# A change to a kernel

A Trainium2 kernel in raw Bass. Each change is traced through the code before it is run; then its result is given, and at the end why.

## The inputs

From the reference program:

~~~python
kernel_name = 'mk_decoder_postln_d1_seqx_r8_d5aff5'
~~~

The reference program's inputs, by name, type and shape:

~~~text
x: float32 [64, 64, 256]
ctx_2048: float32 [64, 64, 256]
mask_1xSxS2_ff0: float32 [1, 64, 64]
L0_attn_qkv: float32 [256, 768]
L0_attn_o_proj: float32 [256, 256]
L0_attn_gamma: float32 [256]
L0_attn_beta: float32 [256]
L0_xattn_Wq: float32 [256, 2048]
L0_xattn_bq: float32 [2048]
L0_xattn_Wk: float32 [256, 512]
L0_xattn_bk: float32 [512]
L0_xattn_Wv: float32 [256, 512]
L0_xattn_bv: float32 [512]
L0_xattn_Wo: float32 [2048, 256]
L0_xattn_qn_w: float32 [128]
L0_xattn_kn_w: float32 [128]
L0_ffn_gate_w: float32 [64, 256]
L0_ffn_gu_w: float32 [64, 128, 256]
L0_ffn_dp_w: float32 [64, 256, 64]
L0_ffn_sh_gate_w: float32 [64, 256]
L0_ffn_sh_up_w: float32 [64, 256]
L0_ffn_sh_down_w: float32 [256, 64]
L0_ffn_sh_gate1_w: float32 [1, 256]
~~~

## The kernel

This version passes the check below. Parts that the changes do not touch are left out, as marked.

~~~python
from collections import namedtuple
from contextlib import ExitStack
import concourse.bass as bass
from concourse import mybir
F32 = mybir.dt.float32
F32R = mybir.dt.float32r
BF16 = mybir.dt.bfloat16
I32 = mybir.dt.int32
U32 = mybir.dt.uint32
ALU = mybir.AluOpType
ACT = mybir.ActivationFunctionType
AX = mybir.AxisListType
P = 128
B, S, D = 64, 64, 256
C = D // P
N = B * S
TILES = N // P
HEADS, KV, HD = 16, 4, 128
PAIRS = HEADS // 2
# ... lines 20 to 27 stand in the diff
SLOT8, TOK, GATE = D, D + TOP_K, D + TOP_K + 1
REGION = 3072
MIDDLE = 15
# ... lines 31 to 39 left out
LN_EPS, RMS_EPS = 1e-5, 1e-6
# ... lines 41 to 43 left out
HI, LO = 0, 1
PASSES = ((HI, HI), (LO, HI), (HI, LO))
def decoder(nc, x, ctx, mask, qkv, o_proj, gamma, beta, wq, bq, wk, bk, wv, bv, wo, qn_w, kn_w, router, gate_up,
# ... lines 47 to 56 left out
    count = kept.enter_context(nc.sbuf_tensor("count", [P, EXPERTS], F32))
    jump = kept.enter_context(nc.sbuf_tensor("jump", [P, EXPERTS], F32))
    w8 = kept.enter_context(nc.sbuf_tensor("w8", [P, TILES, TOP_K], F32))
    attention = {name: nc.alloc_semaphore(name) for name in ATTENTION_SIGNALS}
    attention_phase(nc, attention, x, ctx, mask, qkv, o_proj, gamma, beta, wq, bq, wk, bk, wv, bv, wo, qn_w, kn_w,
# ... lines 62 to 72 left out
Tile = namedtuple("Tile", "n slot uses")
def wait_alone(eng, signal, count, held):
    eng.wait_ge(signal, count)
# ... lines 76 to 87 stand in the diff
qt_copied scored cross_masked cross_max cross_shifted cross_exp cross_sum cross_recip cross_probs cross_pt
cross_pt_copied cross_out ot_hi ot_lo cross_proj h2_done h2_stats h2_moments h2_var h2_rstd x2_normed x2_transposed
x2t_copied routed logits_copied top8 top_removed top_mask top_bias route_exp shared_exp route_kept route_sum
# ... lines 91 to 94 left out
""".split()
def attention_phase(nc, sig, x, ctx, mask, qkv, o_proj, gamma, beta, wq, bq, wk, bk, wv, bv, wo, qn_w, kn_w, router,
                    x1_d, slot_d, row_d, meta_d, count, jump):
# ... lines 98 to 104 stand in the diff
        o_w = sb("o_w", [P, C, D])
        router_w = sb("router_w", [P, C, EXPERTS + 1])
        stage_b = sb("stage_b", [P, HEADS * D])
# ... lines 108 to 113 left out
        identity = sb("identity", [P, P])
# ... lines 115 to 119 left out
        x_res = sb("x_res", [P, D])
# ... lines 121 to 123 left out
        x_rs = sb("x_rs", [P, 1])
        x_hat = sb("x_hat", [P, D])
        x_g = sb("x_g", [P, D])
# ... lines 127 to 143 stand in the diff
        h1_ve = sb("h1_ve", [P, 1])
        h1_rs = sb("h1_rs", [P, 1])
        x1 = sb("x1", [P, D])
        x1t = [sb(f"x1t{n}", [P, C, P], F32R) for n in (HI, LO)]
        ctx_in = sb("ctx_in", [P, C, P])
        x1_res = sb("x1_res", [P, D])
        ctxt = [sb(f"ctxt{n}", [P, C, P], F32R) for n in (HI, LO)]
# ... lines 151 to 158 left out
        q_work = sb("q_work", [P, 2 * QW])
        q2 = q_work[:, 0:QW].rearrange("p (h d) -> p h d", d=HD)
        q2s = q_work[:, QW:2 * QW].rearrange("p (h d) -> p h d", d=HD)
# ... lines 162 to 170 left out
        o2t = [sb(f"o2t{n}", [P, HEADS, P], F32R) for n in (HI, LO)]
# ... lines 172 to 178 left out
        x2t = sb("x2t", [P, C, P])
# ... lines 180 to 184 left out
        before = sb("before", [P, P], BF16)
# ... lines 186 to 203 left out
        bank_a, bank_b, bank_c, bank_d, bank_e = bank("bank_a", 2), bank("bank_b", 1), bank("bank_c", 2), \
            bank("bank_d", 2), bank("bank_e", 1)
        def split3(w):
            return w.rearrange("(c p) n -> p c n", p=P)
        def at(tile, stage, *which):
            if tile is not None:
                stage(tile.n, *which)
        def at_slot(tile, stage, *which):
            if tile is not None:
# ... lines 213 to 220 stand in the diff
        def pipeline(eng, step, until=TILES, ahead=None, middle=None):
            def peeled(i):
                step(*(Tile(i - k, (i - k) % 2, (i - k) // 2) if 0 <= i - k < TILES else None
# ... lines 224 to 228 left out
            def looped(low, high):
                with eng.Fori(low // 2, high // 2) as two:
# ... lines 231 to 242 left out
        def _(sp):
# ... lines 244 to 249 left out
            def load_x_residual(t):
                sp.wait_ge(sig["h1_done"], t)
                sp.dma_start(x_res[:, :], x[bass.ts(t, P), :]).then_inc(sig["x_res_loaded"], 16)
# ... lines 253 to 271 left out
            def more(t):
                return t is not None and not (isinstance(t, int) and t + 1 >= TILES)
# ... lines 274 to 284 left out
            for part, source in ((gamma_b, gamma), (beta_b, beta)):
                sp.dma_start(part[:, :], source.partition_broadcast(P)).then_inc(sig["norm_loaded"], 16)
            sp.dma_start(q_work[:, 0:C * 3 * D].rearrange("p (c n) -> p c n", c=C), split3(qkv))\
              .then_inc(sig["qkv_loaded"], 16)
            kv_stage = stage_b[:, 0:C * 2 * KW].rearrange("p (c n) -> p c n", c=C)
# ... lines 290 to 296 stand in the diff
                    k = min(8, n - first)
                    sp.dma_start(pages[:, first:first + k, :], zeros[:, :].unsqueeze(1).to_broadcast([P, k, XW]))\
                      .then_inc(sig["slots_cleared"], 16)
            def ahead(i):
                if i == 1:
                    sp.wait_ge(sig["wkv_lo"], 1)
                    sp.dma_start(stage_b[:, :].rearrange("p (h n) -> p h n", h=HEADS),
                                 wo.rearrange("(h p) n -> p h n", p=P)).then_inc(sig["wo_loaded"], 16)
# ... lines 305 to 314 left out
        def _(pool):
# ... lines 316 to 320 left out
            nc.gpsimd.memset(p1t[:, :], 1.0).then_inc(sig["order_made"], 1)
# ... lines 322 to 334 left out
            nc.gpsimd.affine_select(out=p1t[:, :], in_=p1t[:, :], compare_op=ALU.is_ge, fill=0.0,
                                    base=-1, pattern=[[1, P]], channel_multiplier=-1).then_inc(sig["order_made"], 1)
            pool.wait_ge(sig["order_made"], 2)
            nc.gpsimd.tensor_copy(before[:, :], p1t[:, :]).then_inc(sig["tables_made"], 1)
            nc.gpsimd.memset(identity[:, :], 0.0).then_inc(sig["identity_zeroed"], 1)
            nc.gpsimd.memset(causal[:, :], 0.0).then_inc(sig["causal_zeroed"], 1)
            pool.wait_ge(sig["identity_zeroed"], 1)
            nc.gpsimd.affine_select(out=identity[:, :], in_=identity[:, :], compare_op=ALU.not_equal, fill=1.0,
# ... lines 343 to 351 left out
            pool.wait_ge(sig["norm_loaded"], 32)
# ... lines 353 to 358 left out
            def power(done, out_, base, width, start, n1):
                pool.wait_ge(sig[start], n1)
# ... lines 361 to 367 left out
            def scale_x(t):
                pool.wait_ge(sig["x_hat"], t + 1)
                nc.gpsimd.tensor_tensor(x_g[:, :], x_hat[:, :], gamma_b[:, :], ALU.mult).then_inc(sig["x_scaled"], 1)
                pool.wait_ge(sig["x_scaled"], t + 1)
                nc.gpsimd.tensor_tensor(x_n[:, :], x_g[:, :], beta_b[:, :], ALU.add).then_inc(sig["x_normed"], 1)
# ... lines 373 to 377 left out
            def square_keys(t):
                pool.wait_ge(sig["k_biased"], t + 1)
                nc.gpsimd.tensor_tensor(k2s[:, :, :], k2[:, :, :], k2[:, :, :], ALU.mult).then_inc(sig["k_squared"], 1)
            def scale_queries(t):
                pool.wait_ge(sig["q_rstd"], 2 * t + 2)
                nc.gpsimd.tensor_tensor(q2s[:, half:, :], q2[:, half:, :],
                                        q2_rs[:, half:].unsqueeze(2).to_broadcast([P, half, HD]),
                                        ALU.mult).then_inc(sig["q_normed_b"], 1)
            def scale_keys(t):
                pool.wait_ge(sig["k_rstd"], t + 1)
                nc.gpsimd.tensor_tensor(k2s[:, :, :], k2[:, :, :], k2_rs[:, :].unsqueeze(2).to_broadcast([P, KV, HD]),
                                        ALU.mult).then_inc(sig["k_normed"], 1)
            def bias_values(t):
                if isinstance(t, int) and t == 0:
                    pool.wait_ge(sig["small_loaded"], 16 * SMALL)
                pool.wait_ge(sig["v2_copied"], t + 1)
                pool.wait_ge(sig["cross_out"], 2 * t)
                nc.gpsimd.tensor_tensor(flat(v2[:, :, :]), v2_new[:, :], bkv_b[:, KW:2 * KW], ALU.add)\
                    .then_inc(sig["v2_biased"], 1)
            def scatter(tile, k):
                t, slot, uses = tile
                if k == 0:
                    if isinstance(t, int) and t == 0:
# ... lines 401 to 428 left out
        def _(pe):
            def transpose_in(target, source):
                for c in range(C):
                    last = nc.tensor.transpose(target[:, c * P:(c + 1) * P], source[:, c * P:(c + 1) * P],
                                               identity[:, :])
                return last
            def product(target, left, right):
                for n, (a, b) in enumerate(PASSES):
                    for c in range(C):
                        last = nc.tensor.matmul(target, left[a][:, c, :], right(b, c), start=(n == 0 and c == 0),
                                                stop=(n == len(PASSES) - 1 and c == C - 1))
                return last
            def x_transpose(t):
                pe.wait_ge(sig["x_normed"], t + 1)
                pe.wait_ge(sig["qkt_copied"], t)
                transpose_in(bank_a[:, 0, :], x_n).then_inc(sig["xn_transposed"], 1)
            def self_project(t):
# ... lines 446 to 485 stand in the diff
            def query_project(t, g):
                if isinstance(t, int) and t == 0 and g == 0:
# ... lines 488 to 494 left out
                product(bank_c[:, g % 2, :], x1t, lambda b, c: wq_w[b][:, c, g * 512:(g + 1) * 512])\
                    .then_inc(sig["q_projected"], 1)
            def key_project(t):
                if isinstance(t, int) and t == 0:
# ... lines 499 to 501 left out
                product(bank_c[:, 0, :], ctxt, lambda b, c: wkv_w[b][:, c, 0:KW]).then_inc(sig["k_projected"], 1)
            def value_project(t):
                pe.wait_ge(sig["q_biased"], 4 * t + 4)
                product(bank_c[:, 1, :], ctxt, lambda b, c: wkv_w[b][:, c, KW:2 * KW]).then_inc(sig["v2_projected"], 1)
            def query_transpose(t, n):
# ... lines 507 to 512 left out
                for h in range(half):
                    last = nc.tensor.transpose(bank_c[:, h // 4, (h % 4) * P:(h % 4 + 1) * P], q2s[:, n * half + h, :],
                                               identity[:, :])
                last.then_inc(sig["q_transposed"], 1)
            def key_transpose(t):
                pe.wait_ge(sig["k_normed"], t + 1)
                if not (isinstance(t, int) and t < 2):
                    pe.wait_ge(sig["logits_copied"], t - 1)
                for g in range(KV):
                    last = nc.tensor.transpose(bank_e[:, 0, g * P:(g + 1) * P], k2s[:, g, :], identity[:, :])
                last.then_inc(sig["k_transposed"], 1)
            def cross_score(t):
                pe.wait_ge(sig["kt_copied"], t + 1)
                pe.wait_ge(sig["qt_copied"], 2 * t + 2)
                for n in range(2):
                    for p in range(PAIRS):
                        last = nc.tensor.matmul(bank_c[:, n, p * S:(p + 1) * S],
                                                q2t[:, n, 2 * p:2 * p + 2, :].rearrange("p h s -> p (h s)"),
                                                k2t[:, p // 2, n * S:(n + 1) * S], start=True, stop=True)
                    last.then_inc(sig["scored"], 1)
            def cross_probs_transpose(t):
                pe.wait_ge(sig["cross_probs"], t + 1)
                pe.wait_ge(sig["h2_done"], t)
                for p in range(PAIRS):
                    last = nc.tensor.transpose(bank_d[:, p // 4, (p % 4) * P:(p % 4 + 1) * P],
                                               s2[:, p, :, :].rearrange("p a b -> p (a b)"), identity[:, :])
                last.then_inc(sig["cross_pt"], 1)
            def cross_attend(t, m):
# ... lines 541 to 545 left out
                for g in range(2 * m, 2 * m + 2):
                    for n in range(2):
                        last = nc.tensor.matmul(bank_d[:, n, (g % 2) * 256:(g % 2 + 1) * 256],
                                                v2[n * S:(n + 1) * S, g, :], p2t[n * S:(n + 1) * S, 2 * g:2 * g + 2, :],
                                                start=True, stop=True)
                last.then_inc(sig["cross_out"], 1)
            def cross_output(t):
                if isinstance(t, int) and t == 0:
                    pe.wait_ge(sig["wo_lo"], 1)
                pe.wait_ge(sig["ot_lo"], 4 * t + 4)
                for n, (a, b) in enumerate(PASSES):
                    for h in range(HEADS):
                        last = nc.tensor.matmul(bank_d[:, 0, 0:D], o2t[a][:, h, :], wo_w[b][:, h, :],
                                                start=(n == 0 and h == 0),
                                                stop=(n == len(PASSES) - 1 and h == HEADS - 1))
                last.then_inc(sig["cross_proj"], 1)
# ... lines 562 to 566 left out
            def route_score(t):
                pe.wait_ge(sig["x2t_copied"], t + 1)
                for c in range(C):
                    last = nc.tensor.matmul(bank_e[:, 0, 0:EXPERTS + 1], x2t[:, c, :], router_w[:, c, :],
                                            start=(c == 0), stop=(c == C - 1))
                last.then_inc(sig["routed"], 1)
            def rank(t):
                if isinstance(t, int) and t == 0:
                    pe.wait_ge(sig["tables_made"], TABLES)
                pe.wait_ge(sig["top_mask"], t + 1)
                pe.wait_ge(sig["kt_copied"], min(t + 3, TILES) if isinstance(t, int) else t + 3)
# ... lines 578 to 580 left out
            def step(a, b, c, d, e, f):
                at(c, self_attend)
                at(d, query_transpose, 0)
# ... lines 584 to 590 stand in the diff
                at(b, self_score)
                at(f, rank)
# ... lines 593 to 600 left out
                at(c, query_project, 3)
                at(b, self_probs_transpose)
                at(d, cross_probs_transpose)
# ... lines 604 to 610 stand in the diff
            def copy(done, target, source, start, count):
                act.wait_ge(sig[start], count)
                nc.scalar.activation(target, source, ACT.Copy).then_inc(sig[done], 1)
            def self_exp(t):
                act.wait_ge(sig["self_bias"], t + 1)
                nc.scalar.activation(p1[:, :], s1[:, :], ACT.Exp, bias=s1_bias[:, :], scale=SELF_SCALE,
                                     accum_out=p1_sum[:, :]).then_inc(sig["self_exp"], 1)
                if isinstance(t, int) and t == 0:
                    copy("wq_hi", flat(wq_w[HI][:, :, :]), q_work[:, :], "wq_loaded", 16)
            def square_queries(t, g):
                act.wait_ge(sig["q_biased"], 4 * t + g + 1)
# ... lines 622 to 640 stand in the diff
                act.wait_ge(sig["v2_projected"], t)
                copy("ctx_hi", flat(ctxt[HI][:, :, :]), flat(ctx_in[:, :, :]), "ctx_loaded", 16 * t + 16)
            def copy_values(t):
                act.wait_ge(sig["v2_biased"], t)
                copy("v2_copied", v2_new[:, :], bank_c[:, 1, :], "v2_projected", t + 1)
            def copy_cross_probs(t):
                copy("cross_pt_copied", flat(p2t[:, :, :]), flat(bank_d[:, :, :]), "cross_pt", t + 1)
            def copy_x2(t):
                act.wait_ge(sig["routed"], t)
                copy("x2t_copied", flat(x2t[:, :, :]), bank_e[:, 0, 0:D], "x2_transposed", t + 1)
            def copy_keys(t):
                if isinstance(t, int) and t == 0:
                    act.wait_ge(sig["key_scale"], 1)
                act.wait_ge(sig["k_transposed"], t + 1)
                nc.scalar.activation(flat(k2t[:, :, :]), bank_e[:, 0, :], ACT.Copy, scale=key_scale[:, :])\
                    .then_inc(sig["kt_copied"], 1)
            def copy_queries(t, n):
                copy("qt_copied", q2t[:, :, n * half:(n + 1) * half, :].rearrange("p b h s -> p h b s"),
                     flat(bank_c[:, :, :]).rearrange("p (h b s) -> p h b s", b=2, s=S), "q_transposed", 2 * t + n + 1)
# ... lines 660 to 663 left out
            def cross_out_high(t, m):
                for n in range(2):
                    copy("ot_hi", o2t[HI][:, m * half:(m + 1) * half, n * S:(n + 1) * S],
                         bank_d[:, n, :].rearrange("p (h s) -> p h s", s=S), "cross_out", 2 * t + m + 1)
            def route_exp(t):
                act.wait_ge(sig["top_bias"], t + 1)
                nc.scalar.activation(rexp[:, :], logits[:, 0:EXPERTS], ACT.Exp, bias=top_neg[:, :])\
                    .then_inc(sig["route_exp"], 1)
                nc.scalar.activation(sh_e[:, :], logits[:, EXPERTS:EXPERTS + 1], ACT.Exp, scale=-1.0)\
# ... lines 673 to 679 stand in the diff
                at(d, copy_queries, 1)
                at(e, cross_out_high, 1)
                at(c, x1_high)
# ... lines 683 to 690 left out
                at(b, copy_self_probs)
                at(d, copy_cross_probs)
                at(c, copy_values)
# ... lines 694 to 709 stand in the diff
            pipeline(act, step, ahead=ahead)
        @block.vector
        def _(dve):
# ... lines 713 to 724 stand in the diff
                    .then_inc(sig[done], 1)
            def x_moments(t):
                dve.wait_ge(sig["x_loaded"], 16 * t + 16)
                moments(x_in, x_stat, x_mv, x_ve, "x", t + 1)
# ... lines 729 to 738 stand in the diff
                dve.wait_ge(sig["self_scored"], t + 1)
                nc.vector.tensor_tensor(s1[:, :], bank_a[:, 1, 0:P], causal[:, :], ALU.add)\
                    .then_inc(sig["self_masked"], 1)
                dve.wait_ge(sig["self_masked"], t + 1)
                nc.vector.reduce_max(s1_max[:, :], s1[:, :], AX.X).then_inc(sig["self_max"], 1)
                dve.wait_ge(sig["self_max"], t + 1)
                nc.vector.tensor_scalar_mul(s1_bias[:, :], s1_max[:, :], -SELF_SCALE).then_inc(sig["self_bias"], 1)
# ... lines 746 to 762 stand in the diff
            def x1_low(t):
                low("x1_lo", flat(x1t[LO][:, :, :]), bank_b[:, 0, 0:D], flat(x1t[HI][:, :, :]), "x1_hi", t + 1)
            def ctx_low(t):
                low("ctx_lo", flat(ctxt[LO][:, :, :]), flat(ctx_in[:, :, :]), flat(ctxt[HI][:, :, :]), "ctx_hi", t + 1)
            def bias_keys(t):
                dve.wait_ge(sig["k_projected"], t + 1)
                nc.vector.tensor_tensor(flat(k2[:, :, :]), bank_c[:, 0, :], bkv_b[:, 0:KW], ALU.add)\
                    .then_inc(sig["k_biased"], 1)
            def mean_square(squares, ss, ve, name, n1):
                nc.vector.tensor_reduce(ss, squares, AX.X, ALU.add).then_inc(sig[name + "_sumsq"], 1)
                dve.wait_ge(sig[name + "_sumsq"], n1)
                nc.vector.tensor_scalar(ve, ss, 1.0 / HD, RMS_EPS, ALU.mult, ALU.add)\
                    .then_inc(sig[name + "_var"], 1)
# ... lines 776 to 778 left out
            def query_bias(t, g):
                dve.wait_ge(sig["q_projected"], 4 * t + g + 1)
                nc.vector.tensor_tensor(q_work[:, g * 512:(g + 1) * 512], bank_c[:, g % 2, :],
                                        bq_b[:, g * 512:(g + 1) * 512], ALU.add).then_inc(sig["q_biased"], 1)
# ... lines 783 to 786 left out
            def query_norm(t):
                dve.wait_ge(sig["q_rstd"], 2 * t + 1)
                nc.vector.tensor_tensor(q2s[:, 0:half, :], q2[:, 0:half, :],
                                        q2_rs[:, 0:half].unsqueeze(2).to_broadcast([P, half, HD]), ALU.mult)\
                    .then_inc(sig["q_normed_a"], 1)
            def cross_mask(t, n):
                dve.wait_ge(sig["scored"], 2 * t + n + 1)
                nc.vector.tensor_tensor(s2[:, :, n, :], bank_c[:, n, :].rearrange("p (a e) -> p a e", e=S),
                                        mask_t[:, :].unsqueeze(1).to_broadcast([P, PAIRS, S]), ALU.add)\
# ... lines 796 to 804 left out
            def cross_sum(t):
                dve.wait_ge(sig["cross_exp"], t + 1)
                nc.vector.tensor_reduce(s2_sum[:, :], rows, AX.X, ALU.add).then_inc(sig["cross_sum"], 1)
                dve.wait_ge(sig["cross_sum"], t + 1)
                nc.vector.reciprocal(s2_rec[:, :], s2_sum[:, :]).then_inc(sig["cross_recip"], 1)
            def cross_normalise(t):
                dve.wait_ge(sig["cross_recip"], t + 1)
                nc.vector.tensor_tensor(rows, rows, s2_rec[:, :].unsqueeze(2).to_broadcast([P, HEADS, S]),
                                        ALU.mult).then_inc(sig["cross_probs"], 1)
# ... lines 814 to 818 left out
            def x2_add(t):
                dve.wait_ge(sig["cross_proj"], t + 1)
                dve.wait_ge(sig["x1_res_loaded"], 16 * t + 16)
                nc.vector.tensor_tensor(h2[:, :], x1_res[:, :], bank_d[:, 0, 0:D], ALU.add).then_inc(sig["h2_done"], 1)
# ... lines 823 to 834 left out
            def route_choose(t):
                n1 = t + 1
                dve.wait_ge(sig["routed"], n1)
                nc.vector.tensor_copy(logits[:, :], bank_e[:, 0, 0:EXPERTS + 1]).then_inc(sig["logits_copied"], 1)
                wait_alone(dve, sig["logits_copied"], n1, sig["dve_held"])
                nc.vector.max(top[:, :], logits[:, 0:EXPERTS]).then_inc(sig["top8"], 1)
                dve.wait_ge(sig["top8"], n1)
# ... lines 842 to 844 left out
                dve.wait_ge(sig["top_removed"], n1)
                nc.vector.tensor_tensor(chosen[:, :], rest[:, :], logits[:, 0:EXPERTS], ALU.not_equal)\
                    .then_inc(sig["top_mask"], 1)
            def route_weigh(tile):
                t, slot, uses = tile
                n1 = t + 1
                dve.wait_ge(sig["top_mask"], n1)
                dve.wait_ge(sig["route_exp"], n1)
                nc.vector.tensor_tensor(rkept[:, :], rexp[:, :], chosen[:, :], ALU.mult).then_inc(sig["route_kept"], 1)
                dve.wait_ge(sig["shared_exp"], n1)
                nc.vector.tensor_scalar_add(sh_p[:, :], sh_e[:, :], 1.0).then_inc(sig["shared_plus"], 1)
                dve.wait_ge(sig["route_kept"], n1)
                nc.vector.tensor_reduce(rsum[:, :], rkept[:, :], AX.X, ALU.add).then_inc(sig["route_sum"], 1)
                dve.wait_ge(sig["shared_plus"], n1)
                nc.vector.reciprocal(xrow[slot][:, GATE:GATE + 1], sh_p[:, :]).then_inc(sig["shared_gate"], 1)
                dve.wait_ge(sig["route_sum"], n1)
                nc.vector.reciprocal(rrec[:, :], rsum[:, :]).then_inc(sig["route_recip"], 1)
                dve.wait_ge(sig["route_recip"], n1)
# ... lines 863 to 865 left out
            def mid_way():
# ... lines 867 to 879 left out
                for k in range(6):
                    dve.wait_ge(sig["mid_step"], 5 + k)
                    old, new, d = scan[k % 2], scan[1 - k % 2], 1 << k
                    nc.vector.tensor_tensor(new[:, EXPERTS:], old[:, EXPERTS:], old[:, EXPERTS - d:2 * EXPERTS - d],
                                            ALU.add).then_inc(sig["mid_step"], 1)
# ... lines 885 to 893 left out
            def place(tile):
                t, slot, uses = tile
                n1 = t + 1
# ... lines 897 to 900 left out
                dve.wait_ge(sig["ranked"], n1)
# ... lines 902 to 905 left out
                dve.wait_ge(sig["placed"], n1)
                if half_way:
# ... lines 908 to 910 left out
                    nc.vector.tensor_tensor(extra[:, :], beyond[:, :], jump[:, :], ALU.mult)                        .then_inc(sig["beyond_moved"], 1)
                    dve.wait_ge(sig["beyond_moved"], n2)
                    nc.vector.tensor_tensor(ranks[:, :], ranks[:, :], extra[:, :], ALU.add).then_inc(sig["moved"], 1)
# ... lines 914 to 916 left out
                wait_alone(dve, sig["slots_kept"], n1, sig["dve_held"])
# ... lines 918 to 951 left out
            def ahead(i):
                if i == 0:
                    dve.wait_ge(sig["causal_made"], 1)
                elif i == 2:
                    dve.wait_ge(sig["small_loaded"], 16 * SMALL)
# ... lines 957 to 972 left out
def expert_phase(nc, sig, gate_up, down, slot_d, row_d, meta_d, y_d, place_d, first_d, bound_d, count, jump, w8):
    with ExitStack() as stack:
        def sb(name, shape, dt=F32):
            return stack.enter_context(nc.sbuf_tensor(name, shape, dt))
        gu = sb("gu", [P, EPAIRS * 512 + 256])
        dp = sb("dp", [INNER, 2, EPAIRS, D])
        identity = sb("identity3", [P, P])
# ... lines 980 to 996 left out
        earlier = sb("earlier", [P, 3])
# ... lines 998 to 1027 left out
        target = [sb(f"target{n}", [P, 2], U32) for n in range(8)]
# ... lines 1029 to 1112 left out
        def _(pool):
            nc.gpsimd.memset(identity[:, :], 0.0).then_inc(sig["identity_zeroed3"], 1)
# ... lines 1115 to 1141 left out
        def _(pe):
# ... lines 1143 to 1160 left out
            def gate_and_up(s):
                if s == 0:
                    pe.wait_ge(sig["shared_in"], 48)
                if s == SHARED_STEPS:
                    pe.wait_ge(sig["weights_in"], 48 * (GROUPS - 1))
# ... lines 1166 to 1207 left out
        def _(act):
            def copy_x(s):
# ... lines 1210 to 1212 left out
                nc.scalar.activation(xt[s % 2][:, :, :, :].rearrange("p j c n -> p (j c n)"), bank_x[:, s % 2, :],
                                     ACT.Copy).then_inc(sig["x_copied"], 1)
# ... lines 1215 to 1235 left out
        def _(dve):
# ... lines 1237 to 1252 left out
            def table_scan(k):
# ... lines 1254 to 1256 left out
                nc.vector.tensor_tensor(new[:, EXPERTS:], old[:, EXPERTS:], old[:, EXPERTS - d:2 * EXPERTS - d],
                                        ALU.add).then_inc(sig["counted_up"], 1)
# ... lines 1259 to 1261 left out
            def table_find(c):
# ... lines 1263 to 1268 left out
                nc.vector.tensor_scalar(junk[:, 1, 0:EXPERTS // 2], scan[0][:, EXPERTS + 1::2], i, None, ALU.is_le,
                                        ALU.add, accum_out=pair[:, c:c + 1]).then_inc(sig["found"], 1)
# ... lines 1271 to 1286 left out
            def table_rows():
# ... lines 1288 to 1292 left out
                nc.vector.scalar_tensor_tensor(place[:, :, 0], pair[:, :], 512.0 - 2 * INNER, scaled[:, 0, :],
                                               ALU.mult, ALU.add).then_inc(sig["depth"], 1)
                nc.vector.scalar_tensor_tensor(place[:, :, 1], pair[:, :], float(D - 2 * EPAIRS * D), scaled[:, 1, :],
                                               ALU.mult, ALU.add).then_inc(sig["depth"], 1)
# ... lines 1297 to 1299 left out
                nc.vector.tensor_tensor(moved[:, :], far[:, :], jumped[:, :], ALU.mult).then_inc(sig["depth"], 1)
                nc.vector.tensor_tensor(skipped[:, :], far[:, :], depth[:, :], ALU.mult).then_inc(sig["depth"], 1)
            def table_starts():
                dve.wait_ge(sig["depth"], 13)
                nc.vector.scalar_tensor_tensor(back[:, :], depth[:, :], float(REGION // P), short[:, :], ALU.is_lt,
                                               ALU.mult).then_inc(sig["depth"], 1)
                nc.vector.scalar_tensor_tensor(bounds[:, 1, :], skipped[:, :], -float(P), held[:, :], ALU.mult, ALU.add)\
                    .then_inc(sig["depth"], 1)
                nc.vector.tensor_tensor(base_row[:, :], start[:, :], moved[:, :], ALU.add).then_inc(sig["depth"], 1)
# ... lines 1309 to 1316 left out
                nc.vector.tensor_tensor(rowi[:, :], first[:, :], base_row[:, :], ALU.add).then_inc(sig["depth"], 1)
                nc.vector.tensor_tensor(bounds[:, 0, :], first[:, :], base_row[:, :], ALU.add).then_inc(sig["depth"], 1)
# ... lines 1319 to 1359 left out
            def gate_inner(s):
# ... lines 1361 to 1363 left out
                nc.vector.tensor_tensor(inter[s % 2][:, :, :], silu[s % 2][:, :, :],
                                        bank_g[:, s % 2, 0:2 * P].rearrange("p (j x) -> p j x", j=2)[:, :, INNER:],
                                        ALU.mult).then_inc(sig["gated"], 1)
            def copy_y(s):
# ... lines 1368 to 1374 left out
                for j in range(2):
                    last = nc.vector.scalar_tensor_tensor(y[s % 4][:, j, :], bank_y[:, s % 2, j * D:(j + 1) * D],
                                                          x_in[s % 8][:, j, GATE:GATE + 1], x_in[s % 8][:, j, 0:D],
                                                          ALU.mult, ALU.add)
                last.then_inc(sig["y_copied"], 1)
            def find_weights(n):
# ... lines 1381 to 1394 left out
                else:
                    dve.wait_ge(sig["w_kept"], t + 1)
                    nc.vector.tensor_reduce(w8[:, t, :], w_match[:, :, :], AX.X, ALU.add).then_inc(sig["w_summed"], 1)
# ... lines 1398 to 1426 left out
def combine_phase(nc, sig, y_d, w8, out):
    with ExitStack() as stack:
        def sb(name, shape, dt=F32):
            return stack.enter_context(nc.sbuf_tensor(name, shape, dt))
        LOADS = 3
        AHEAD = 2
        BY_DVE = TOP_K - AHEAD
# ... lines 1434 to 1438 left out
        stat = sb("stat", [P, 2, 6])
        mv = sb("mv", [P, 4, 2])
        ve = sb("ve", [P, 4])
# ... lines 1442 to 1477 left out
        def _(act):
            def weigh(t):
# ... lines 1480 to 1482 left out
                for n in range(AHEAD):
                    nc.scalar.activation(weighed[t % 4][:, n, :], rows[t % LOADS][:, BY_DVE + n, :], ACT.Copy,
                                         scale=w8[:, t, BY_DVE + n:BY_DVE + n + 1]).then_inc(sig["weighed"], 1)
# ... lines 1486 to 1496 left out
        def _(dve):
            def add(t, k):
# ... lines 1499 to 1508 left out
            def stats(t):
                dve.wait_ge(sig["summed"], BY_DVE * (t + 1))
                nc.vector.bn_stats(stat[:, t % 2, :], total[t % 4][:, :]).then_inc(sig["stats"], 1)
            def moments(t):
                dve.wait_ge(sig["stats"], t + 1)
                nc.vector.bn_aggr(mv[:, t % 4, :], stat[:, t % 2, :]).then_inc(sig["moments"], 1)
            def spread(t):
                dve.wait_ge(sig["moments"], t + 1)
                nc.vector.tensor_scalar_add(ve[:, t % 4:t % 4 + 1], mv[:, t % 4, 1:2], LN_EPS).then_inc(sig["var"], 1)
            def norm(t):
# ... lines 1519 to 1521 left out
                nc.vector.tensor_scalar(result[t % 4][:, :], total[t % 4][:, :], mv[:, t % 4, 0:1],
                                        rs[:, t % 4:t % 4 + 1], ALU.subtract, ALU.mult).then_inc(sig["normed"], 1)
# ... lines 1524 to 1571 left out
~~~

## The check

Each version is built for the chip and then run in the instruction-level simulator with its race detector on. The run must end, and the outputs must be finite and agree with the reference within bounds. A version can fail by a data race, a semaphore race, a deadlock, NaN or inf, wrong values, a read of memory that it has not written, or a refusal by the build. The simulator fills memory that was never written with NaN and refuses most reads of bytes that still belong to an earlier tile.

## Change 1, to the kernel above

~~~diff
--- before.py
+++ after.py
@@ -20,8 +20,6 @@
 QW, KW = HEADS * HD, KV * HD
 EXPERTS, INNER, TOP_K = 64, 64, 8
 EPAIRS = EXPERTS // 2 + 1
-GROUP = 3
-GROUPS = EPAIRS // GROUP
 GROUP = 3
 GROUPS = EPAIRS // GROUP
 XW = 272
@@ -76,12 +74,12 @@
     eng.sem_inc(held)
 ATTENTION_SIGNALS = """
 dve_held sp_held
-norm_loaded qkv_loaded wkv_loaded wq_loaded wo_loaded small_loaded
+norm_loaded qkv_loaded o_loaded fused_turned fused_copied fused_made wkv_loaded wq_loaded wo_loaded small_loaded
 qkv_hi qkv_lo wkv_hi wkv_lo wq_hi wq_lo wo_hi wo_lo
 key_scale_a key_scale constants identity_zeroed identity_made causal_zeroed causal_half causal_made
 x_loaded x_res_loaded x1_res_loaded x1_stored x_stats x_moments x_var x_rstd x_hat x_scaled x_normed xn_transposed
-xn_hi xn_lo qk_projected v_projected qk_copied v_copied qk_transposed qkt_copied self_scored self_masked self_max
-self_bias self_exp self_recip self_probs self_pt self_pt_copied self_out self_ot self_proj h1_done h1_stats h1_moments h1_var
+xn_hi xn_full xn_lo qk_projected qk_copied qk_transposed qkt_copied self_scored self_masked self_max
+self_bias self_exp self_recip self_pt self_pt_copied self_proj h1_done h1_stats h1_moments h1_var
 h1_rstd x1_normed x1_transposed x1_hi x1_lo
 ctx_loaded ctx_hi ctx_lo k_projected v2_projected k_biased v2_copied v2_biased k_squared k_sumsq k_var k_rstd
 k_normed k_transposed kt_copied q_projected q_biased q_squared q_sumsq q_var q_rstd q_normed_a q_normed_b q_transposed
@@ -98,7 +96,7 @@
     with ExitStack() as stack:
         def sb(name, shape, dt=F32):
             return stack.enter_context(nc.sbuf_tensor(name, shape, dt))
-        qkv_w = [sb(f"qkv_w{n}", [P, C, 3 * D], F32R) for n in (HI, LO)]
+        qkv_w = [sb(f"qkv_w{n}", [P, C, 2 * D], F32R) for n in (HI, LO)]
         wq_w = [sb(f"wq_w{n}", [P, C, QW], F32R) for n in (HI, LO)]
         wkv_w = [sb(f"wkv_w{n}", [P, C, 2 * KW], F32R) for n in (HI, LO)]
         wo_w = [sb(f"wo_w{n}", [P, HEADS, D], F32R) for n in (HI, LO)]
@@ -127,17 +125,16 @@
         x_n = sb("x_n", [P, D])
         xnt = [sb(f"xnt{n}", [P, C, P], F32R) for n in (HI, LO)]
         qk = sb("qk", [P, 2 * D])
-        v = sb("v", [P, D])
-        qkt = sb("qkt", [P, 2 * C, P])
+        v = qk[:, D:2 * D]
+        tt = sb("tt", [P, C, P])
+        xnf = sb("xn_full", [P, C, P])
         s1 = sb("s1", [P, P])
         s1_max = sb("s1_max", [P, 1])
         s1_bias = sb("s1_bias", [P, 1])
         p1 = sb("p1", [P, P])
         p1_sum = sb("p1_sum", [P, 1])
         p1_rec = sb("p1_rec", [P, 1])
-        p1n = sb("p1n", [P, P])
         p1t = sb("p1t", [P, P])
-        o1t = sb("o1t", [P, C, P])
         h1 = sb("h1", [P, D])
         h1_stat = sb("h1_stat", [P, 6])
         h1_mv = sb("h1_mv", [P, 2])
@@ -213,8 +210,10 @@
                 stage(tile, *which)
         def flat(a):
             return a.rearrange("p a b -> p (a b)")
+        qkv_stage = q_work[:, 0:C * 3 * D].rearrange("p (c n) -> p c n", c=C)
+        turned = [q_work[:, (3 + n) * 2 * D:(4 + n) * 2 * D].rearrange("p (k n) -> p k n", k=C) for n in range(3)]
         half = HEADS // 2
-        SMALL = 9
+        SMALL = 8
         LAG = 5
         FIRST = LAG + 1
         TABLES = 7
@@ -290,7 +289,7 @@
             sp.dma_start(kv_stage[:, :, 0:KW], split3(wk)).then_inc(sig["wkv_loaded"], 16)
             sp.dma_start(kv_stage[:, :, KW:2 * KW], split3(wv)).then_inc(sig["wkv_loaded"], 16)
             sp.dma_start(ctx_in[:, :, :], ctx[:, :, 0:P]).then_inc(sig["ctx_loaded"], 16)
-            sp.wait_ge(sig["qkv_lo"], 1)
+            sp.wait_ge(sig["fused_made"], 1)
             sp.dma_start(q_work[:, :].rearrange("p (c n) -> p c n", c=C), split3(wq)).then_inc(sig["wq_loaded"], 16)
             def clear(pages, n):
                 for first in range(0, n, 8):
@@ -446,40 +445,26 @@
                 if isinstance(t, int) and t == 0:
                     pe.wait_ge(sig["qkv_lo"], 1)
                 pe.wait_ge(sig["xn_lo"], t + 1)
-                product(bank_a[:, 1, :], xnt, lambda b, c: qkv_w[b][:, c, 0:2 * D]).then_inc(sig["qk_projected"], 1)
-                product(bank_a[:, 0, 0:D], xnt, lambda b, c: qkv_w[b][:, c, 2 * D:3 * D])\
-                    .then_inc(sig["v_projected"], 1)
+                product(bank_a[:, 1, :], xnt, lambda b, c: qkv_w[b][:, c, :]).then_inc(sig["qk_projected"], 1)
             def self_transpose(t):
                 pe.wait_ge(sig["qk_copied"], t + 1)
-                pe.wait_ge(sig["v_copied"], t + 1)
-                for c in range(2 * C):
+                for c in range(C):
                     last = nc.tensor.transpose(bank_a[:, 0, c * P:(c + 1) * P], qk[:, c * P:(c + 1) * P],
                                                identity[:, :])
                 last.then_inc(sig["qk_transposed"], 1)
             def self_score(t):
                 pe.wait_ge(sig["qkt_copied"], t + 1)
                 for c in range(C):
-                    last = nc.tensor.matmul(bank_a[:, 1, 0:P], qkt[:, c, :], qkt[:, C + c, :], start=(c == 0),
+                    last = nc.tensor.matmul(bank_a[:, 1, 0:P], tt[:, c, :], xnf[:, c, :], start=(c == 0),
                                             stop=(c == C - 1))
                 last.then_inc(sig["self_scored"], 1)
             def self_probs_transpose(t):
-                pe.wait_ge(sig["self_probs"], t + 1)
+                pe.wait_ge(sig["self_exp"], t + 1)
                 pe.wait_ge(sig["x1_lo"], t)
-                nc.tensor.transpose(bank_b[:, 0, 0:P], p1n[:, :], identity[:, :]).then_inc(sig["self_pt"], 1)
+                nc.tensor.transpose(bank_b[:, 0, 0:P], p1[:, :], identity[:, :]).then_inc(sig["self_pt"], 1)
             def self_attend(t):
                 pe.wait_ge(sig["self_pt_copied"], t + 1)
-                for c in range(C):
-                    last = nc.tensor.matmul(bank_b[:, 0, c * P:(c + 1) * P], v[:, c * P:(c + 1) * P], p1t[:, :],
-                                            start=True, stop=True)
-                last.then_inc(sig["self_out"], 1)
-            def self_output(t):
-                if isinstance(t, int) and t == 0:
-                    pe.wait_ge(sig["small_loaded"], 16 * SMALL)
-                pe.wait_ge(sig["self_ot"], t + 1)
-                for c in range(C):
-                    last = nc.tensor.matmul(bank_b[:, 0, 0:D], o1t[:, c, :], o_w[:, c, :], start=(c == 0),
-                                            stop=(c == C - 1))
-                last.then_inc(sig["self_proj"], 1)
+                nc.tensor.matmul(bank_b[:, 0, 0:D], p1t[:, :], v, start=True, stop=True).then_inc(sig["self_proj"], 1)
             def x1_transpose(t):
                 pe.wait_ge(sig["x1_normed"], t + 1)
                 transpose_in(bank_b[:, 0, :], x1).then_inc(sig["x1_transposed"], 1)
@@ -584,7 +569,6 @@
                 at_slot(f, x2_transpose)
                 at(b, self_project)
                 at(f, route_score)
-                at(c, self_output)
                 at(b, self_transpose)
                 at(d, key_transpose)
                 at(d, query_transpose, 1)
@@ -604,7 +588,26 @@
                 at(c, key_project)
                 at(c, value_project)
                 at(d, cross_attend, 0)
+            def fuse():
+                pe.wait_ge(sig["qkv_loaded"], 16)
+                for n, target in enumerate((bank_c[:, 0, :], bank_c[:, 1, :], bank_d[:, 0, :])):
+                    for k in range(C):
+                        for c in range(C):
+                            last = nc.tensor.transpose(target[:, k * D + c * P:k * D + (c + 1) * P],
+                                                       qkv_stage[:, c, n * D + k * P:n * D + (k + 1) * P], identity[:, :])
+                    last.then_inc(sig["fused_turned"], 1)
+                pe.wait_ge(sig["fused_copied"], 3)
+                pe.wait_ge(sig["o_loaded"], 16)
+                for c in range(C):
+                    for k in range(C):
+                        nc.tensor.matmul(bank_d[:, c, 0:D], turned[0][:, k, c * P:(c + 1) * P], turned[1][:, k, :],
+                                         start=(k == 0), stop=(k == C - 1))
+                    for k in range(C):
+                        last = nc.tensor.matmul(bank_d[:, c, D:2 * D], turned[2][:, k, c * P:(c + 1) * P], o_w[:, k, :],
+                                                start=(k == 0), stop=(k == C - 1))
+                last.then_inc(sig["fused_made"], 1)
             pe.wait_ge(sig["identity_made"], 1)
+            fuse()
             pipeline(pe, step)
         @block.scalar
         def _(act):
@@ -622,19 +625,16 @@
                 nc.scalar.activation(q2s[:, 4 * g:4 * g + 4, :], q2[:, 4 * g:4 * g + 4, :], ACT.Square)\
                     .then_inc(sig["q_squared"], 1)
             def x_high(t):
+                copy("xn_full", flat(xnf[:, :, :]), bank_a[:, 0, 0:D], "xn_transposed", t + 1)
                 copy("xn_hi", flat(xnt[HI][:, :, :]), bank_a[:, 0, 0:D], "xn_transposed", t + 1)
                 if isinstance(t, int) and t == 1:
                     copy("wo_hi", flat(wo_w[HI][:, :, :]), stage_b[:, :], "wo_loaded", 16)
             def copy_qk(t):
                 copy("qk_copied", qk[:, :], bank_a[:, 1, :], "qk_projected", t + 1)
-            def copy_v(t):
-                copy("v_copied", v[:, :], bank_a[:, 0, 0:D], "v_projected", t + 1)
             def copy_qkt(t):
-                copy("qkt_copied", flat(qkt[:, :, :]), bank_a[:, 0, :], "qk_transposed", t + 1)
+                copy("qkt_copied", flat(tt[:, :, :]), bank_a[:, 0, 0:D], "qk_transposed", t + 1)
             def copy_self_probs(t):
                 copy("self_pt_copied", p1t[:, :], bank_b[:, 0, 0:P], "self_pt", t + 1)
-            def copy_self_out(t):
-                copy("self_ot", flat(o1t[:, :, :]), bank_b[:, 0, 0:D], "self_out", t + 1)
             def x1_high(t):
                 copy("x1_hi", flat(x1t[HI][:, :, :]), bank_b[:, 0, 0:D], "x1_transposed", t + 1)
             def ctx_high(t):
@@ -673,7 +673,6 @@
                     .then_inc(sig["shared_exp"], 1)
             def step(a, b, c, d, e, f):
                 at(b, copy_qk)
-                at(b, copy_v)
                 at(f, route_exp)
                 at(b, copy_qkt)
                 at(d, copy_keys)
@@ -694,16 +693,19 @@
                 at(d, cross_out_high, 0)
                 at(e, copy_x2)
                 at(c, copy_queries, 0)
-                at(b, copy_self_out)
-            copy("qkv_hi", flat(qkv_w[HI][:, :, :]), q_work[:, 0:C * 3 * D], "qkv_loaded", 16)
+            act.dma_start(o_w[:, :, :], split3(o_proj)).then_inc(sig["o_loaded"], 16)
             for part, source in ((bq_b[:, :], bq), (bkv_b[:, 0:KW], bk), (bkv_b[:, KW:2 * KW], bv)):
                 act.dma_start(part, source.partition_broadcast(P)).then_inc(sig["small_loaded"], 16)
             for n in range(2):
                 act.dma_start(mask_t[n * S:(n + 1) * S, :], mask).then_inc(sig["small_loaded"], 16)
             act.dma_start(qn_c[:, :], qn_w.rearrange("(p a) -> p a", a=1)).then_inc(sig["small_loaded"], 16)
             act.dma_start(kn_c[:, :], kn_w.rearrange("(p a) -> p a", a=1)).then_inc(sig["small_loaded"], 16)
-            act.dma_start(o_w[:, :, :], split3(o_proj)).then_inc(sig["small_loaded"], 16)
             act.dma_start(router_w[:, :, :], split3(router)).then_inc(sig["small_loaded"], 16)
+            for n, source in enumerate((bank_c[:, 0, :], bank_c[:, 1, :], bank_d[:, 0, :])):
+                act.wait_ge(sig["fused_turned"], n + 1)
+                nc.scalar.activation(flat(turned[n]), source, ACT.Copy, scale=0.5 if n == 2 else 1.0)\
+                    .then_inc(sig["fused_copied"], 1)
+            copy("qkv_hi", flat(qkv_w[HI][:, :, :]), flat(bank_d[:, :, :]), "fused_made", 1)
             def ahead(i):
                 if i == 0:
                     copy("wkv_hi", flat(wkv_w[HI][:, :, :]), stage_b[:, 0:C * 2 * KW], "wkv_loaded", 32)
@@ -713,12 +715,12 @@
             def low(done, target, source, high, ready, count):
                 dve.wait_ge(sig[ready], count)
                 nc.vector.tensor_tensor(target, source, high.bitcast(F32), ALU.subtract).then_inc(sig[done], 1)
-            def moments(source, stat, mv, ve, name, n1):
+            def moments(source, stat, mv, ve, name, n1, eps=LN_EPS):
                 nc.vector.bn_stats(stat[:, :], source[:, :]).then_inc(sig[name + "_stats"], 1)
                 wait_alone(dve, sig[name + "_stats"], n1, sig["dve_held"])
                 nc.vector.bn_aggr(mv[:, :], stat[:, :]).then_inc(sig[name + "_moments"], 1)
                 dve.wait_ge(sig[name + "_moments"], n1)
-                nc.vector.tensor_scalar_add(ve[:, :], mv[:, 1:2], LN_EPS).then_inc(sig[name + "_var"], 1)
+                nc.vector.tensor_scalar_add(ve[:, :], mv[:, 1:2], eps).then_inc(sig[name + "_var"], 1)
             def normalise(done, target, source, mv, rs, name, n1):
                 dve.wait_ge(sig[name + "_rstd"], n1)
                 nc.vector.tensor_scalar(target, source[:, :], mv[:, 0:1], rs[:, :], ALU.subtract, ALU.mult)\
@@ -729,10 +731,10 @@
             def x_norm(t):
                 normalise("x_hat", x_hat[:, :], x_in, x_mv, x_rs, "x", t + 1)
                 if isinstance(t, int) and t == 0:
-                    low("qkv_lo", flat(qkv_w[LO][:, :, :]), q_work[:, 0:C * 3 * D], flat(qkv_w[HI][:, :, :]),
+                    low("qkv_lo", flat(qkv_w[LO][:, :, :]), flat(bank_d[:, :, :]), flat(qkv_w[HI][:, :, :]),
                         "qkv_hi", 1)
             def x_low(t):
-                low("xn_lo", flat(xnt[LO][:, :, :]), bank_a[:, 0, 0:D], flat(xnt[HI][:, :, :]), "xn_hi", t + 1)
+                low("xn_lo", flat(xnt[LO][:, :, :]), flat(xnf[:, :, :]), flat(xnt[HI][:, :, :]), "xn_hi", t + 1)
                 if isinstance(t, int) and t == 1:
                     low("wo_lo", flat(wo_w[LO][:, :, :]), stage_b[:, :], flat(wo_w[HI][:, :, :]), "wo_hi", 1)
             def self_mask(t):
@@ -746,17 +748,16 @@
             def self_normalise(t):
                 dve.wait_ge(sig["self_exp"], t + 1)
                 nc.vector.reciprocal(p1_rec[:, :], p1_sum[:, :]).then_inc(sig["self_recip"], 1)
-                dve.wait_ge(sig["self_recip"], t + 1)
-                nc.vector.tensor_scalar_mul(p1n[:, :], p1[:, :], p1_rec[:, :]).then_inc(sig["self_probs"], 1)
                 if isinstance(t, int) and t == 0:
                     low("wq_lo", flat(wq_w[LO][:, :, :]), q_work[:, :], flat(wq_w[HI][:, :, :]), "wq_hi", 1)
             def x1_add(t):
                 dve.wait_ge(sig["self_proj"], t + 1)
                 dve.wait_ge(sig["x_res_loaded"], 16 * t + 16)
-                nc.vector.scalar_tensor_tensor(h1[:, :], x_res[:, :], 2.0, bank_b[:, 0, 0:D], ALU.mult, ALU.add)\
+                dve.wait_ge(sig["self_recip"], t + 1)
+                nc.vector.scalar_tensor_tensor(h1[:, :], bank_b[:, 0, 0:D], p1_rec[:, :], x_res[:, :], ALU.mult, ALU.add)\
                     .then_inc(sig["h1_done"], 1)
                 dve.wait_ge(sig["h1_done"], t + 1)
-                moments(h1, h1_stat, h1_mv, h1_ve, "h1", t + 1)
+                moments(h1, h1_stat, h1_mv, h1_ve, "h1", t + 1, LN_EPS / 4)
             def x1_norm(t):
                 dve.wait_ge(sig["x1_stored"], 16 * t)
                 normalise("x1_normed", x1[:, :], h1, h1_mv, h1_rs, "h1", t + 1)
~~~

### Trace

1. The hunks, in order.
- Constants: a duplicate `GROUP`/`GROUPS` pair goes.
- Signals: `o_loaded`, `fused_turned`, `fused_copied`, `fused_made`, `xn_full` come; `v_projected`, `v_copied`, `self_probs`, `self_out`, `self_ot` go.
- `qkv_w` shrinks to [128, 2, 512]; `v` becomes `qk[:, 256:512]`; `tt`, `xnf` are new; `qkt`, `p1n`, `o1t` go.
- `qkv_stage` and `turned` are views of `q_work`; `SMALL` drops from 9 to 8.
- SP: the `wq` load into `q_work` waits on `fused_made`.
- PE: one projection into `bank_a[:, 1]`; scores from `tt`, `xnf`; `p1` transposed; one attend matmul into `bank_b`; `self_output` goes; `fuse()` uses `bank_c`, `bank_d`.
- ACT: `x_high` copies twice; `copy_v`, `copy_self_out` go; `o_w` gets its own semaphore; three `turned` copies; `qkv_hi` reads `bank_d`.
- DVE: `eps` argument; `qkv_lo` reads `bank_d`; `xn_lo` reads `xnf`; `x1_add` scales by `p1_rec`.

2. Arithmetic. `turned[n][d, k, i]` = W_n[c·128+i', k·128+d], which is W_n transposed. The first fused product gives A = Wq·Wkᵀ in `bank_d[:, c, 0:256]`, and the second gives B = 0.5·Wv·Wo in `256:512`. Then `qk` = [xn·A, xn·B], and the score `ttᵀ·xnf` = xn·Wq·Wkᵀ·xnᵀ, with queries on partitions as before. The attend output is P·(xn·B) as [query, 256]. `h1` = that·`p1_rec` + x = half of (2x + attention). Variance falls by 4 and `LN_EPS / 4` matches it, so the normalised result is unchanged.

3. Layout of `q_work` (4096 columns). `qkv_stage` covers 0:1536. `turned` covers 1536:2048, 2048:2560, 2560:3072. These ranges are disjoint and in bounds. Transpose targets reach `k*D + c*P` = 384:512, inside one bank. `flat(bank_d)` has 1024 columns, equal to `flat(qkv_w)` = 2·512.

4. `fuse()` order. Does ACT read a bank PE is writing? The copy for n waits on `fused_turned` ≥ n+1, and the three targets are three different banks. The products into `bank_d[:, 0]` follow `pe.wait_ge(sig["fused_copied"], 3)`, so the third copy has finished. Within a bank the A group (k = 0, 1) ends before the B group's `start`, which clears bits and leaves data. `o_w` is covered by `o_loaded` ≥ 16. All operands are fp32 SBUF, with outputs in PSUM.

5. The `wq` load over `q_work`. It waits on `fused_made`, attached to the last matmul. The Trainium skill, TensorE: Matmul & The Clock Gate, states that matmuls complete in program order, so PE's reads of `turned` and `qkv_stage` are done. ACT's writes of `turned` precede through `fused_copied` ≥ 3. `qkv_hi` and `qkv_lo` no longer read `q_work`. The WAR closes.

6. `bank_d` after fusing. `qkv_hi` waits on `fused_made`, and `qkv_lo` waits on `qkv_hi`, so ACT and DVE do not overlap there. PE next writes `bank_d` in the cross stages, after `self_project(0)` has waited on `qkv_lo` ≥ 1. `bank_c` writes come after `fused_copied` ≥ 3.

7. Small loads. The printed ACT loads are 3 + 2 + 1 + 1 + 1 = 8, against `SMALL = 8`, giving 128; the old count of 9 included `o_w`. The removed `self_output` carried PE's wait on `small_loaded`. `router_w` is still reached through Pool's wait in `bias_values(0)` and DVE's wait at `i == 2`, whose results feed the chain ending in `x2t_copied`, which `route_score` waits on.

8. Deadlock at start. The ACT copies need `fused_turned`, which needs `qkv_loaded` (SP, issued before its new wait) and `identity_made` (Pool). `fused_made` needs `o_loaded`, ACT's first DMA. `wkv` and `ctx` loads are issued before SP blocks. No cycle appears in the printed lines; the position of SP's first `x` load is left out.

9. `xnf`, read by `x_low`. ACT issues `copy("xn_full", ...)` then `copy("xn_hi", ...)`. DVE's `low("xn_lo", ..., flat(xnf), ..., "xn_hi", t + 1)` waits only on `xn_hi`. No printed line waits on `xn_full`. Is the write of `xnf` ordered before DVE's read? The order rests on `xn_full` completing before `xn_hi`'s increment on ScalarE. The Trainium skill, PSUM — Partial Sum Buffer, calls the ScalarE queue strict FIFO, and it names an increment on the producing instruction as the completion signal. `xn_hi`'s increment sits on a later datapath instruction of the same FIFO engine, of equal size (256 columns). Whether that counts as completion of the earlier write the Trainium skill does not say. This is the open point for t = 0 and every tile.

10. `xnf`, read by PE and rewritten. `self_score(t)` waits on `qkt_copied` ≥ t+1, several ACT instructions and cross-engine hops after `xn_full(t)`. WAR: `xn_full(t+1)` waits on `xn_transposed` ≥ t+2. That orders it after `self_score(t)` only if `x_transpose` for tile a follows `at(b, self_score)` in PE's step. The printed head of the step runs `self_attend` to `rank` without `x_transpose`, so it sits in lines 593 to 600, after `self_score`. DVE's read in `x_low(t)` precedes `self_project(t)`, hence `x_transpose(t+1)`. Closed.

11. `qk` now holds `v`. `self_attend(t)` reads it at the head of PE step t+2. `copy_qk(t+1)` overwrites it after `qk_projected` ≥ t+2, from `at(b, self_project)` later in the same step. For t = 0: attend(0), then project(1), then the copy. Matmul order closes it; t = 31 has no later writer.

12. `bank_a[:, 0]`. Removed wait: `v_copied`. `self_transpose(t)` now overwrites xnᵀ after `qk_copied`, downstream of `xn_lo`, `xn_hi`. `self_project(t+1)` writes `bank_a[:, 1]` after `xn_lo` ≥ t+2, which DVE issues in an unprinted order relative to `self_mask(t)`; that pair is not altered by the change.

13. `p1`, `p1_sum`, `p1_rec`. The transpose now waits on `self_exp` ≥ t+1. `self_exp(t+1)` rewrites `p1` after `self_bias` ≥ t+2, downstream of `self_score(t+1)`, which PE issues after `self_probs_transpose(t)`. The reciprocal of `p1_sum(t)` precedes DVE's `self_bias(t+1)`. `x1_add(t)` waits on `self_recip` ≥ t+1. The next reciprocal lies one DVE step on, and `x1_add(t)` needs `self_proj` from the head of PE step t+2, well before `self_exp(t+1)`. The DVE step list is left out, and so is any placement of `self_normalise(t+1)` ahead of `x1_add(t)`.

14. `bank_b`. Removed waits: `self_out`, `self_ot`, `small_loaded`. The chain is now `self_pt` → `self_pt_copied` → `self_proj` → `h1_done` → `x1_normed` → `x1_transpose`. Each link is a printed wait. The new `scalar_tensor_tensor` has one PSUM tensor input, and its SBUF operands start at partition 0.

15. Weighing. The arithmetic, shapes, counts and bank orders close on printed lines, and SBUF use shrinks. The riskiest new access is DVE's read of `xnf` in `x_low`; the line that covers it is the wait on `xn_hi` ≥ t+1, one instruction behind the writer on a FIFO engine. If the detector does not accept that, a data race comes first. Rounding from the fused weights is a smaller risk. The forecast is a pass.

Verdict before the run: it passes the check (chance of passing: 66 in 100).

### Result

The version passed the check. It also gave the right result on a Trainium2 chip.

## Why change 1 passed

A near version failed with a data race:

~~~text
PsumBankConflict: PSUM bank conflict (core 0): DVE READ(bank_a) and the earlier Activation READ(bank_a) both use PSUM bank 0, partitions 0-31, and nothing orders them: the earlier instruction is Activation instruction #16 and engine DVE is only synchronized with Activation instructions through #15.
Prior Instruction I-2635 : ACT Activation wait:S[xn_transposed]>=1 out=[dt.float32@xn_full_set:[[256, 128], [1, 256]]] in=[dt.float32@bank_a_set:[[1024, 128], [1, 256]], 0, 1, 0] func=ActivationFunctionType.Copy  update:S[xn_full]++1
[cut]
~~~

From that version to this one:

~~~diff
--- before.py
+++ after.py
@@ -626,6 +626,6 @@
                     .then_inc(sig["q_squared"], 1)
             def x_high(t):
+                copy("xn_full", flat(xnf[:, :, :]), bank_a[:, 0, 0:D], "xn_transposed", t + 1)
                 copy("xn_hi", flat(xnt[HI][:, :, :]), bank_a[:, 0, 0:D], "xn_transposed", t + 1)
-                copy("xn_full", flat(xnf[:, :, :]), bank_a[:, 0, 0:D], "xn_transposed", t + 1)
                 if isinstance(t, int) and t == 1:
                     copy("wo_hi", flat(wo_w[HI][:, :, :]), stage_b[:, :], "wo_loaded", 16)
@@ -735,5 +735,5 @@
                         "qkv_hi", 1)
             def x_low(t):
-                low("xn_lo", flat(xnt[LO][:, :, :]), bank_a[:, 0, 0:D], flat(xnt[HI][:, :, :]), "xn_hi", t + 1)
+                low("xn_lo", flat(xnt[LO][:, :, :]), flat(xnf[:, :, :]), flat(xnt[HI][:, :, :]), "xn_hi", t + 1)
                 if isinstance(t, int) and t == 1:
                     low("wo_lo", flat(wo_w[LO][:, :, :]), stage_b[:, :], flat(wo_w[HI][:, :, :]), "wo_hi", 1)
~~~

The tightest place is the transposed xn in `bank_a[:, 0, 0:D]`, which ScalarE now reads twice per tile. In the near version `x_high` issued `xn_hi` first and `xn_full` second, while `x_low` still read `bank_a[:, 0, 0:D]` after waiting only on `xn_hi`. The message matches: I-2635 (out `xn_full_set`, in `bank_a_set`) is Activation instruction #16, and DVE is synchronized only through #15, likely the `xn_hi` copy.

The rule comes from the Trainium skill, PSUM — Partial Sum Buffer: two engines on one bank and quadrant at once collide, reads against reads included. The message agrees. The message also shows how the checker counts: a wait on one Activation copy covers that engine's compute instructions through it.

This version issues `copy("xn_full", ...)` before `copy("xn_hi", ...)`, so the wait on `xn_hi` ≥ t+1 lies behind both PSUM reads and behind the write of `xnf`. It also has `low("xn_lo", ..., flat(xnf[:, :, :]), ...)` read SBUF, so that instruction leaves `bank_a` alone. The reorder alone likely removes the conflict. The moved read alone would likely leave the write of `xnf` unordered. No run of either half alone is shown.

In the kernel before the change, DVE also read `bank_a`, but `xn_hi` was ScalarE's only read of xn transposed, and the wait covered it.

The trace in hindsight. Step 9 decided it: it found DVE's read of `xnf` behind the wait on `xn_hi`, which step 15 named the riskiest access, and left open whether that wait covers the earlier `xn_full` copy. The pass settles this for the checker, and the near version's "synchronized with Activation instructions through #15" shows the counting. The rounding doubt of step 15 is settled for these inputs.

No conclusion of the trace proves false here, but two claims overstate what is printed. Step 14 calls each link a printed wait, yet the link from `h1_done` to `x1_normed` runs through `h1_rstd`, whose producer is left out. Step 15 says the bank orders close on printed lines, yet step 12 leaves an order on `bank_a[:, 1]` to the unprinted DVE step list.

The trace did not state that a DVE read of `bank_a` beside a ScalarE read would conflict. Steps 8, 10, 12 and 13 rested on left-out lines: SP's first `x` load, the place of `x_transpose` in PE's step, and the DVE step list. Step 7's path to `router_w` also crosses unprinted lines.

To carry over. When a second ScalarE copy out of a PSUM bank is added and the other engine is ordered only by its wait on a ScalarE copy's semaphore, check that this semaphore sits on the last of those copies or on a later ScalarE compute instruction. A VectorE read of the same bank and quadrant needs that order even when both accesses are reads.
